# Re-paced first aggregation: adjacency-scatter and row-gather interleave built from one shared order list, with the DRAM clearing of the adjacency buffer spread over the plain groups

A Trainium2 kernel in raw Bass, reviewed for correctness before it was run.

## The reference

~~~python
import numpy as np
import jax
import jax.numpy as jnp
def _softmax(x, axis=-1):
    return jax.nn.softmax(x, axis=axis)
def _gelu(x):
    return jax.nn.gelu(x, approximate=True)
def _silu(x):
    return jax.nn.silu(x)
def _sigmoid(x):
    return jax.nn.sigmoid(x)
def _layernorm(x, axis=-1, eps=1e-05):
    m = jnp.mean(x, axis=axis, keepdims=True)
    v = jnp.var(x, axis=axis, keepdims=True)
    return (x - m) / jnp.sqrt(v + eps)
def _scatter_add(tgt, idx, src, axis=0):
    return tgt.at[idx].add(src)
def _segment_sum(src, seg, n):
    return jax.ops.segment_sum(src, seg, n)
kernel_name = 'mk_gnn_preln_d4_gnn_r8_c96fd2'
def setup_inputs(seed: int=0):
    np.random.seed(seed)
    _w = jnp.asarray
    def _rec_inputs():
        import jax
        import jax.numpy as jnp
        _gk = jax.random.key(seed)
        x = -0.0001006 + 1 * jax.random.normal(jax.random.fold_in(_gk, 1), (12500, 96), jnp.float32)
        src = jax.random.randint(jax.random.fold_in(_gk, 2), (200000,), 0, 12500, jnp.int32)
        dst = jax.random.randint(jax.random.fold_in(_gk, 3), (200000,), 0, 12500, jnp.int32)
        _o = jnp.argsort(dst, stable=True)
        src = src[_o]
        dst = dst[_o]
        edge_attr_96 = jax.random.uniform(jax.random.fold_in(_gk, 12), (200000, 96), jnp.float32, 0.0, 1.11111)
        return (x, src, dst, edge_attr_96)
    x, src, dst, edge_attr_96 = _rec_inputs()
    def _L0_gnn_setup():
        import jax, jax.numpy as jnp
        import numpy as np
        N_NODES = 6250
        N_EDGES = 100000
        D = 96
        DEPTH = 2
        key = jax.random.key(seed)
        ks = jax.random.split(key, 8)
        scale = 1.0 / np.sqrt(D)
        x = jax.random.normal(ks[0], (N_NODES, D), dtype=jnp.float32)
        W0 = jax.random.normal(ks[1], (DEPTH, D, D), dtype=jnp.float32) * scale
        b0 = jnp.zeros((DEPTH, D), dtype=jnp.float32)
        W1 = jax.random.normal(ks[2], (DEPTH, D, D), dtype=jnp.float32) * scale
        b1 = jnp.zeros((DEPTH, D), dtype=jnp.float32)
        W2 = jax.random.normal(ks[3], (DEPTH, 2 * D, D), dtype=jnp.float32) * (1.0 / np.sqrt(2 * D))
        b2 = jnp.zeros((DEPTH, D), dtype=jnp.float32)
        edge_src = jax.random.randint(ks[4], (N_EDGES,), 0, N_NODES, dtype=jnp.int64 if jax.config.jax_enable_x64 else jnp.int32)
        edge_dst = jnp.sort(jax.random.randint(ks[5], (N_EDGES,), 0, N_NODES, dtype=jnp.int64 if jax.config.jax_enable_x64 else jnp.int32))
        return {'x': x, 'W0': W0, 'b0': b0, 'W1': W1, 'b1': b1, 'W2': W2, 'b2': b2, 'edge_src': edge_src, 'edge_dst': edge_dst}
    _L0_gnn_all = _L0_gnn_setup()
    _L0_gnn_in = {k: v for k, v in _L0_gnn_all.items() if k in ('W0', 'b0', 'W1', 'b1', 'W2', 'b2')}
    del _L0_gnn_all
    def _L1_gnn_setup():
        import jax, jax.numpy as jnp
        import numpy as np
        N_NODES = 6250
        N_EDGES = 100000
        D_IN = 96
        D_OUT = 96
        key = jax.random.key(seed)
        k1, k2, k3, k4 = jax.random.split(key, 4)
        x = jax.random.normal(k1, (N_NODES, D_IN), dtype=jnp.float32)
        edge_index = jax.random.randint(k2, (2, N_EDGES), 0, N_NODES, dtype=jnp.int64)
        W = jax.random.normal(k3, (D_IN, D_OUT), dtype=jnp.float32) * (1.0 / np.sqrt(D_IN))
        b = jax.random.normal(k4, (D_OUT,), dtype=jnp.float32) * 0.01
        return {'x': x, 'edge_index': edge_index, 'W': W, 'b': b}
    _L1_gnn_all = _L1_gnn_setup()
    _L1_gnn_in = {k: v for k, v in _L1_gnn_all.items() if k in ('W', 'b')}
    del _L1_gnn_all
    def _L2_gnn_setup():
        import jax, jax.numpy as jnp
        import numpy as np
        N_NODES = 6250
        N_EDGES = 100000
        D_IN = 96
        D_HID = 96
        D_OUT = 96
        def gcn_conv(x, W, b, src, dst, num_nodes):
            deg = jax.ops.segment_sum(jnp.ones_like(dst, dtype=x.dtype), dst, num_segments=num_nodes)
            dinv = jnp.where(deg > 0, jax.lax.rsqrt(deg), 0.0)
            norm = dinv[src] * dinv[dst]
            h = x @ W
            msg = h[src] * norm[:, None]
            out = jax.ops.segment_sum(msg, dst, num_segments=num_nodes)
            return out + b
        key = jax.random.key(seed)
        ks = jax.random.split(key, 8)
        x = jax.random.normal(ks[0], (N_NODES, D_IN), dtype=jnp.float32)
        edge_index = jax.random.randint(ks[1], (2, N_EDGES), 0, N_NODES, dtype=jnp.int64)
        s_in = 1.0 / np.sqrt(D_IN)
        s_h = 1.0 / np.sqrt(D_HID)
        W1 = jax.random.normal(ks[2], (D_IN, D_HID), dtype=jnp.float32) * s_in
        b1 = jnp.zeros((D_HID,), dtype=jnp.float32)
        W2 = jax.random.normal(ks[3], (D_HID, D_HID), dtype=jnp.float32) * s_h
        b2 = jnp.zeros((D_HID,), dtype=jnp.float32)
        W3 = jax.random.normal(ks[4], (D_HID, D_OUT), dtype=jnp.float32) * s_h
        b3 = jnp.zeros((D_OUT,), dtype=jnp.float32)
        return {'x': x, 'edge_index': edge_index, 'W1': W1, 'b1': b1, 'W2': W2, 'b2': b2, 'W3': W3, 'b3': b3}
    _L2_gnn_all = _L2_gnn_setup()
    _L2_gnn_in = {k: v for k, v in _L2_gnn_all.items() if k in ('W1', 'b1', 'W2', 'b2', 'W3', 'b3')}
    del _L2_gnn_all
    def _L3_gnn_setup():
        import jax, jax.numpy as jnp
        import numpy as np
        N_NODES = 6250
        N_EDGES = 100000
        D = 96
        EDGE_DROP = 0.1
        key = jax.random.key(seed)
        ks = jax.random.split(key, 12)
        d2 = 2 * D
        s1 = 1.0 / np.sqrt(d2)
        s2 = 1.0 / np.sqrt(D)
        h = jax.random.normal(ks[0], (N_NODES, D), dtype=jnp.float32)
        src = jax.random.randint(ks[1], (N_EDGES,), 0, N_NODES, dtype=jnp.int32)
        dst = jax.random.randint(ks[2], (N_EDGES,), 0, N_NODES, dtype=jnp.int32)
        Wm1 = jax.random.uniform(ks[3], (d2, D), jnp.float32, -s1, s1)
        bm1 = jnp.zeros((D,), jnp.float32)
        Wm2 = jax.random.uniform(ks[4], (D, D), jnp.float32, -s2, s2)
        bm2 = jnp.zeros((D,), jnp.float32)
        Wu1 = jax.random.uniform(ks[5], (d2, D), jnp.float32, -s1, s1)
        bu1 = jnp.zeros((D,), jnp.float32)
        Wu2 = jax.random.uniform(ks[6], (D, D), jnp.float32, -s2, s2)
        bu2 = jnp.zeros((D,), jnp.float32)
        keep = 1.0 - EDGE_DROP
        drop_mask = (jax.random.uniform(ks[7], (N_EDGES, D)) < keep).astype(jnp.float32) / keep
        return {'h': h, 'Wm1': Wm1, 'bm1': bm1, 'Wm2': Wm2, 'bm2': bm2, 'Wu1': Wu1, 'bu1': bu1, 'Wu2': Wu2, 'bu2': bu2, 'drop_mask': drop_mask, 'src': src, 'dst': dst}
    _L3_gnn_all = _L3_gnn_setup()
    _L3_gnn_in = {k: v for k, v in _L3_gnn_all.items() if k in ('Wm1', 'bm1', 'Wm2', 'bm2', 'Wu1', 'bu1', 'Wu2', 'bu2')}
    del _L3_gnn_all
    return {'x': x, 'src': src, 'dst': dst, 'edge_attr_96': edge_attr_96, 'L0_gnn_W0': _L0_gnn_in['W0'], 'L0_gnn_b0': _L0_gnn_in['b0'], 'L0_gnn_W1': _L0_gnn_in['W1'], 'L0_gnn_b1': _L0_gnn_in['b1'], 'L0_gnn_W2': _L0_gnn_in['W2'], 'L0_gnn_b2': _L0_gnn_in['b2'], 'L1_gnn_W': _L1_gnn_in['W'], 'L1_gnn_b': _L1_gnn_in['b'], 'L2_gnn_W1': _L2_gnn_in['W1'], 'L2_gnn_b1': _L2_gnn_in['b1'], 'L2_gnn_W2': _L2_gnn_in['W2'], 'L2_gnn_b2': _L2_gnn_in['b2'], 'L2_gnn_W3': _L2_gnn_in['W3'], 'L2_gnn_b3': _L2_gnn_in['b3'], 'L3_gnn_Wm1': _L3_gnn_in['Wm1'], 'L3_gnn_bm1': _L3_gnn_in['bm1'], 'L3_gnn_Wm2': _L3_gnn_in['Wm2'], 'L3_gnn_bm2': _L3_gnn_in['bm2'], 'L3_gnn_Wu1': _L3_gnn_in['Wu1'], 'L3_gnn_bu1': _L3_gnn_in['bu1'], 'L3_gnn_Wu2': _L3_gnn_in['Wu2'], 'L3_gnn_bu2': _L3_gnn_in['bu2']}
def reference(x, src, dst, edge_attr_96, L0_gnn_W0, L0_gnn_b0, L0_gnn_W1, L0_gnn_b1, L0_gnn_W2, L0_gnn_b2, L1_gnn_W, L1_gnn_b, L2_gnn_W1, L2_gnn_b1, L2_gnn_W2, L2_gnn_b2, L2_gnn_W3, L2_gnn_b3, L3_gnn_Wm1, L3_gnn_bm1, L3_gnn_Wm2, L3_gnn_bm2, L3_gnn_Wu1, L3_gnn_bu1, L3_gnn_Wu2, L3_gnn_bu2):
    import jax
    import jax.numpy as jnp
    def _L0_gnn_ref(x, W0, b0, W1, b1, W2, b2, edge_src, edge_dst):
        import jax, jax.numpy as jnp
        import numpy as np
        N_NODES = 6250
        N_EDGES = 100000
        D = 96
        DEPTH = 2
        n = x.shape[0]
        depth = W0.shape[0]
        for i in range(depth):
            h_self = x @ W1[i] + b1[i]
            h_nb = x @ W0[i] + b0[i]
            agg = jax.ops.segment_sum(h_nb[edge_src], edge_dst, num_segments=n)
            x = jnp.concatenate([h_self, agg], axis=-1) @ W2[i] + b2[i]
            x = x / jnp.std(x, axis=-1, ddof=1, keepdims=True)
        return x
    def _L1_gnn_ref(x, edge_index, W, b):
        import jax, jax.numpy as jnp
        import numpy as np
        N_NODES = 6250
        N_EDGES = 100000
        D_IN = 96
        D_OUT = 96
        num_nodes = x.shape[0]
        src, dst = (edge_index[0], edge_index[1])
        messages = x[src] @ W + b
        out = jax.ops.segment_sum(messages, dst, num_segments=num_nodes)
        deg = jax.ops.segment_sum(jnp.ones((dst.shape[0],), dtype=x.dtype), dst, num_segments=num_nodes)
        deg = jnp.clip(deg, 1.0, None)
        return out / deg[:, None]
    def _L2_gnn_ref(x, edge_index, W1, b1, W2, b2, W3, b3):
        import jax, jax.numpy as jnp
        import numpy as np
        N_NODES = 6250
        N_EDGES = 100000
        D_IN = 96
        D_HID = 96
        D_OUT = 96
        def gcn_conv(x, W, b, src, dst, num_nodes):
            deg = jax.ops.segment_sum(jnp.ones_like(dst, dtype=x.dtype), dst, num_segments=num_nodes)
            dinv = jnp.where(deg > 0, jax.lax.rsqrt(deg), 0.0)
            norm = dinv[src] * dinv[dst]
            h = x @ W
            msg = h[src] * norm[:, None]
            out = jax.ops.segment_sum(msg, dst, num_segments=num_nodes)
            return out + b
        num_nodes = x.shape[0]
        loop = jnp.arange(num_nodes, dtype=edge_index.dtype)
        src = jnp.concatenate([edge_index[0], loop])
        dst = jnp.concatenate([edge_index[1], loop])
        h = gcn_conv(x, W1, b1, src, dst, num_nodes)
        h = jax.nn.relu(h)
        h = gcn_conv(h, W2, b2, src, dst, num_nodes)
        h = jax.nn.relu(h)
        return gcn_conv(h, W3, b3, src, dst, num_nodes)
    def _L3_gnn_ref(h, Wm1, bm1, Wm2, bm2, Wu1, bu1, Wu2, bu2, drop_mask, src, dst):
        import jax, jax.numpy as jnp
        import numpy as np
        N_NODES = 6250
        N_EDGES = 100000
        D = 96
        EDGE_DROP = 0.1
        n = h.shape[0]
        e = jnp.concatenate([h[src], h[dst]], axis=-1)
        e = jax.nn.relu(e @ Wm1 + bm1) @ Wm2 + bm2
        e = e * drop_mask
        m = jax.ops.segment_sum(e, dst, num_segments=n)
        z = jnp.concatenate([h, m], axis=-1)
        h_new = jax.nn.relu(z @ Wu1 + bu1) @ Wu2 + bu2
        return h_new
    edge_index = jnp.stack([src, dst])
    h = jnp.maximum(_layernorm(x, axis=-1), 0.0)
    x = x + _L0_gnn_ref(h, L0_gnn_W0, L0_gnn_b0, L0_gnn_W1, L0_gnn_b1, L0_gnn_W2, L0_gnn_b2, src, dst)
    h = jnp.maximum(_layernorm(x, axis=-1), 0.0)
    x = x + _L1_gnn_ref(h, edge_index, L1_gnn_W, L1_gnn_b)
    h = jnp.maximum(_layernorm(x, axis=-1), 0.0)
    x = x + _L2_gnn_ref(h, edge_index, L2_gnn_W1, L2_gnn_b1, L2_gnn_W2, L2_gnn_b2, L2_gnn_W3, L2_gnn_b3)
    h = jnp.maximum(_layernorm(x, axis=-1), 0.0)
    x = x + _L3_gnn_ref(h, L3_gnn_Wm1, L3_gnn_bm1, L3_gnn_Wm2, L3_gnn_bm2, L3_gnn_Wu1, L3_gnn_bu1, L3_gnn_Wu2, L3_gnn_bu2, edge_attr_96, src, dst)
    return x
_drawn_inputs = setup_inputs
def setup_inputs(seed=0):
    import zlib
    import numpy as np
    out = dict(_drawn_inputs(seed))
    spreads = {'L0_gnn_b0': (0.0, 0.1),
     'L0_gnn_b1': (0.0, 0.585),
     'L0_gnn_b2': (0.0, 0.443),
     'L2_gnn_b1': (0.0, 0.272),
     'L2_gnn_b2': (0.0, 0.1),
     'L2_gnn_b3': (0.0, 0.1),
     'L3_gnn_bm1': (0.0, 0.1),
     'L3_gnn_bm2': (0.0, 0.1),
     'L3_gnn_bu1': (0.0, 0.33),
     'L3_gnn_bu2': (0.0, 0.1)}
    factors = {'L1_gnn_b': 8.0}
    for name, (base, spread) in spreads.items():
        noise = np.random.default_rng([zlib.crc32(name.encode()), seed]).standard_normal(out[name].shape)
        drawn = base * np.exp(spread * noise) if base else spread * noise
        out[name] = jnp.asarray(drawn.astype(out[name].dtype))
    for name, factor in factors.items():
        out[name] = (out[name] * factor).astype(out[name].dtype)
    return out
~~~

## The kernel before

This version passed the check below.

Parts that the change does not touch are left out, as marked.

~~~python
from contextlib import ExitStack
import concourse.bass as bass
from concourse import mybir
F32 = mybir.dt.float32
I32 = mybir.dt.int32
I16 = mybir.dt.int16
BF16 = mybir.dt.bfloat16
ALU = mybir.AluOpType
ACT = mybir.ActivationFunctionType
AX = mybir.AxisListType.X
N, D = 12500, 96
E = 200000
NP, NJ = 125, 100
CH = 10
PAIRS = NJ // CH // 2
P = 128
TPG = 8
GE = P * TPG
GROUPS = -(-E // GE)
LAST = E - GE
MASKED = (GROUPS * GE - E) // TPG
WIN = 128
EXTRA = (N - 1) // WIN
DG = GROUPS // 2
DT = DG * TPG
DB = 50
MB, MR = 7, DT // 7
AC = 5
ACW = NJ // AC * WIN
KW = GE + 2 * P
FAR = -1.0e6
EPS = 1e-5
SETUP_ROWS = 10
SETUP_EXTRA = SETUP_ROWS + 4 + 16 + 4
SETUP_TURNED = SETUP_EXTRA + 3
SETUP_KEYS = SETUP_TURNED + 6 + 1 + 4
SETUP_PLACES = SETUP_KEYS + 16
SETUP_ADDR = SETUP_PLACES + 9
SETUP_DONE = SETUP_ADDR + 7 + 2
DEGREES = SETUP_DONE + 4
def build(nc, t, out):
    ctx = ExitStack()
    with ctx:
        def sb(name, shape, dt=F32):
            return ctx.enter_context(nc.sbuf_tensor(name, shape, dt))
        def sem(name):
            return ctx.enter_context(nc.semaphore(name))
        def dram(name, shape):
            return nc.dram_tensor(name, shape, F32, kind="Internal").ap()
        table = dram("table", (N, D))
        qtable = dram("qtable", (N + WIN, D))
        degs = dram("degs", (1, N))
        table_rows = table.rearrange("(p j) f -> p (j f)", j=NJ)
        q_rows = qtable[0:N, :].rearrange("(p j) f -> p (j f)", j=NJ)
        x_node_rows = t["x"].rearrange("(p j) f -> p (j f)", j=NJ)
        xres = dram("xres", (N, D)).rearrange("(p j) f -> p (j f)", j=NJ)
        keys = dram("keys", (1, DT * P + 2 * P))
        amat = nc.dram_tensor("amat", (DB * P * NJ * WIN, 1), BF16, kind="Internal").ap()
        amat_rows = amat.rearrange("(r n) a -> r (n a)", n=NJ * WIN)
        out_rows = out.rearrange("(p j) f -> p (j f)", j=NJ)
        AGG = sb("AGG", [D + 1, N + WIN])
        PARTS = sb("PARTS", [P, NJ * 3 * D], BF16)
        SRC = sb("SRC", [P, GROUPS * TPG], I32)
        REL = sb("REL", [P, GROUPS * TPG])
        G = sb("G", [P, 2, TPG, D + 1])
        IDX = sb("IDX", [P, 2, TPG], I32)
        QW = sb("QW", [P, 2, D])
        work = sb("work", [P, 11720])
        CW = CH * D
        XC = work[:, 0:CW]
        SQ = work[:, CW:2 * CW]
        H = [work[:, (2 + k) * CW:(3 + k) * CW] for k in range(2)]
        SW = CH * NP
        AGS = [work[0:D + 1, 4 * CW + k * SW:4 * CW + (k + 1) * SW] for k in range(2)]
        HTS = [work[0:D + 1, 4 * CW + (2 + k) * SW:4 * CW + (3 + k) * SW] for k in range(2)]
        QB = G[:, :, :, :].rearrange("p k i f -> p (k i f)")[:, 0:CW]
        R1 = work[:, 8840:9800]
        XL = [work[:, 9800 + k * CW:9800 + (k + 1) * CW] for k in range(2)]
        AB = [work[:, a:a + ACW // 2].bitcast(BF16) for a in (2048, 3328, 4608, 8840, 10120)]
        DSB = work[:, 5888:5888 + 3 * D]
        KB = [work[:, 8840 + k * KW:8840 + (k + 1) * KW] for k in range(2)]
        JUNK = work[:, 2048:2048 + 3 * P // 2].bitcast(BF16)
        ZERO = work[:, 5408:5408 + ACW // 4].bitcast(BF16)
        OH = [work[:, k * TPG * WIN:(k + 1) * TPG * WIN].rearrange("p (i w) -> p i w", i=TPG) for k in range(2)]
        ATTR = [work[:, 2048 + k * TPG * D:2048 + (k + 1) * TPG * D] for k in range(2)]
        OHT = work[:, 3584:3584 + GE]
        MSG = work[:, 4608:4608 + TPG * D].rearrange("p (i f) -> p i f", i=TPG)
        PRE = work[:, 5376:5376 + TPG * D].rearrange("p (i f) -> p i f", i=TPG)
        RT = work[0:D + 1, 4 * CW + 2 * SW:4 * CW + 2 * SW + GE]
        DSTI = work[:, 0:GROUPS * TPG].bitcast(I32)
        XTAB = work[:, 1600:1600 + 3 * GROUPS].rearrange("p (c g) -> p c g", c=3)
        XEQ = work[:, 2200:2200 + GROUPS]
        XM = work[:, 2400:2400 + GROUPS]
        XD = work[:, 2600:2600 + 4 * P].rearrange("p (c k) -> p c k", c=4)
        WR = work[:, 4 * CW:4 * CW + 11 * D].rearrange("p (c f) -> p c f", c=11)
        WTR = work[:, 4 * CW + 11 * D:4 * CW + 11 * D + 4 * P].rearrange("p (c k) -> p c k", c=4)
        MS, MD, MF0, MF1, MF2, MF3 = (work[:, 6300 + k * MB * P:6300 + (k + 1) * MB * P] for k in range(6))
        MT = work[:, 2048:2048 + 2 * DT].rearrange("p (c t) -> p c t", c=2)
        IOI = work[:, 3200:3200 + GROUPS + 1].bitcast(I32)
# ... lines 100 to 103 left out
        IOF = sb("IOF", [P, GROUPS])
        PCOL = sb("PCOL", [P, 1])
        SHIFT = sb("SHIFT", [P, P])
        XREL = sb("XREL", [P, TPG])
# ... lines 108 to 110 left out
        XI = sb("XI", [1, 3 * P], I32)
        NX = sb("NX", [1, 1], I32)
        DEG = sb("DEG", [P, NJ])
        DINV = sb("DINV", [P, NJ])
        RDEG = sb("RDEG", [P, NJ])
# ... lines 116 to 119 left out
        KEYC = sb("KEYC", [P, DT])
        ADDR = sb("ADDR", [P, DT], I32)
        MULT = sb("MULT", [P, DT])
        SIDX = sb("SIDX", [P, 2, TPG], I32)
        SVAL = sb("SVAL", [P, 2, TPG], BF16)
        FAST = sb("FAST", [1, 1], I32)
        okrow = sb("okrow", [1, 8])
        W = sb("W", [P, 18 * D])
        BASE_I, LAST_I = rowi[:, 0:GROUPS], rowi[:, GROUPS:2 * GROUPS]
        C_ROW, CX_ROW, BASE_F, NE_ROW = (rowf[:, k * GROUPS:(k + 1) * GROUPS] for k in range(4))
        def wt(k, rows=D + 1, n=1):
            return W[0:rows, k * D:(k + n) * D]
        w_self, w_nb = [wt(0), wt(1)], [wt(2), wt(3)]
        w_l1 = wt(4)
# ... lines 134 to 140 left out
        PS = ctx.enter_context(nc.psum_tensor("PS", [P, 8, 512], F32))
# ... lines 142 to 217 left out
        TURN_B, Q_B, PRE_B, OUT_B = (0, 4), (2, 3), (5, 6), (1, 7)
        EWIN = PS[0:D, OUT_B[0], 4 * D:4 * D + WIN]
        HE = GE // 2
        PHASES = ["in", "l0a", "l0b", "l1", "l2a", "l2b", "l2c"]
        NCH = NJ // CH
        NONE = "the tables are built on the chip from destinations in range"
        def cols(view, j0, n=CH):
            return view[:, 0:N].rearrange("f (p j) -> f j p", j=NJ)[:, bass.ds(j0, n), :]
        def c3(ap):
            return ap[0:NP, :].rearrange("p (j f) -> p j f", f=D)
        def banks(b):
            return PS[0:NP, b:b + 2, 0:5 * D].rearrange("p b (j f) -> p b j f", f=D)
        def c4(ap):
            return ap[0:NP, :].rearrange("p (b j f) -> p b j f", b=2, f=D)
        def per_block(v):
            return v.rearrange("p (b j) -> p b j", b=2).unsqueeze(3).to_broadcast([NP, 2, 5, D])
        def per_block3(v):
            return v.unsqueeze(2).to_broadcast([NP, CH, D])
        def load(eng, etype, ap, hi):
            return nc.values_load(ap, engines=[etype], min_val=0, max_val=hi,
                                  skip_runtime_bounds_check_because=NONE)
        block = ctx.enter_context(nc.Block())
        ET = mybir.EngineType
        @block.sync
        def _(sp):
# ... lines 243 to 277 left out
            for k, name in enumerate(("L2_gnn_b1", "L2_gnn_b2", "L2_gnn_b3")):
                sp.dma_start(b_l2[k], row(t[name]).to_broadcast([P, D])).then_inc(s_w, 16)
            stores = [0]
            def node_stores(phase):
# ... lines 282 to 295 left out
            for at in (0, P + DT * P):
                sp.dma_start(keys[:, at:at + P], mones[:, :]).then_inc(s_key, 16)
            sp.dma_start(keys[0, P:P + DT * P].rearrange("(b r e) -> r b e", b=MB, e=P),
                         MF1[0:MR, :].rearrange("r (b e) -> r b e", b=MB)).then_inc(s_key, 16)
# ... lines 300 to 303 left out
            sp.wait_ge(n_lo, 2 + NCH)
            with sp.Fori(0, DG // 2) as i:
                for k in range(2):
                    sp.wait_ge(s_cnt, i * 16 + (8 * k + 8))
                    sp.dma_start(KB[k], keys[:, bass.ds((i * 2 + k) * GE, KW)].to_broadcast([P, KW])
                                 ).then_inc(s_kb[k], 16)
            sp.wait_ge(a_acc, 2 + GROUPS)
# ... lines 311 to 317 left out
            for phase in range(1, 6):
                node_stores(phase)
                b0 = (phase - 1) * DB
                with sp.If(fast > 0):
                    sp.wait_ge(n_lo, 2 + (phase + 1) * NCH)
                    sp.wait_ge(n_tr, 2 + NCH * max(0, phase - 2))
                    sp.wait_ge(s_scat, 16 * DT)
                    with sp.Fori(0, DB) as d:
                        for m in range(AC):
                            sp.wait_ge(d_mm, d * AC + (b0 * AC + m + 1))
                            sp.dma_start(AB[m], amat_rows[bass.ds(d * P, P), m * ACW:(m + 1) * ACW]
                                         ).then_inc(d_ld[m], 16)
            with sp.Fori(0, PAIRS) as i:
# ... lines 331 to 342 left out
            def attributes(row):
                return t["edge_attr_96"][bass.ds(row, GE), :].rearrange("(p i) f -> p (i f)", i=TPG)
            def edge_loads(g, row, k):
                sp.wait_ge(e_sum, g + 1)
# ... lines 347 to 370 left out
        def _(pool):
# ... lines 372 to 381 left out
            pool.memset(ident[:, :], 0.0).then_inc(s_const, 1)
            pool.wait_ge(s_const, 10)
            pool.affine_select(out=ident[:, :], in_=ident[:, :], compare_op=ALU.not_equal, fill=1.0,
                               base=0, pattern=[[-1, P]], channel_multiplier=1).then_inc(s_const, 1)
            pool.wait_ge(s_dv, SETUP_ADDR)
            pool.tensor_tensor(ADDR[:, :], MT[:, 0, :].bitcast(I32), MT[:, 1, :].bitcast(I32), ALU.add
                               ).then_inc(s_addr, 1)
            pool.wait_ge(s_ready, 1)
            n_extra = load(pool, ET.Pool, NX[0:1, 0:1], EXTRA)
            def gather(k, i, done):
                pool.indirect_dma_start(G[:, k, i, 0:D], None, table,
                                        bass.IndirectOffsetOnAxis(ap=IDX[:, k, i:i + 1], axis=0)).then_inc(done, 16)
            def group(k, when, idx, done):
                pool.wait_ge(idx, when)
                pool.nop(nofuse=True)
                for i in range(TPG):
                    gather(k, i, done)
            def extras(a):
                with pool.If(n_extra > 0):
                    with pool.Fori(0, EXTRA) as j:
                        group(0, j + (a * EXTRA + 1), x_idx, x_rows[a // 4])
            def first_aggregation():
                pool.wait_ge(n_st, 2 + NCH)
                pool.nop(nofuse=True)
                with pool.Fori(0, 25) as i:
                    for k in range(2):
                        group(k, i * 2 + (k + 1), a_idx, a_rows[0][k])
                def mixed(i, groups, eights):
                    gathers = [(g, n) for g in range(groups) for n in range(TPG)]
                    at = 0
                    for e in range(eights):
                        for n in range(TPG):
                            for _ in range(1 + (n % 2 == 0)) if gathers else ():
                                if at < len(gathers):
                                    g, m = gathers[at]
                                    if m == 0:
                                        pool.wait_ge(a_idx, i * 6 + (51 + g))
                                        pool.nop(nofuse=True)
                                    gather(g % 2, m, a_rows[0][g % 2])
                                    at += 1
                            if n == 0:
                                pool.wait_ge(s_fill, i * 4 + (e + 1))
                                pool.nop(nofuse=True)
                            if e or n:
                                pool.wait_ge(s_scat, i * (16 * TPG * 4) + 16 * (e * TPG + n))
                                pool.nop(nofuse=True)
                            pool.indirect_dma_start(
                                amat, bass.IndirectOffsetOnAxis(ap=SIDX[:, e % 2, n:n + 1], axis=0),
                                SVAL[:, e % 2, n:n + 1], None).then_inc(s_scat, 16)
                    while at < len(gathers):
                        g, m = gathers[at]
                        if m == 0:
                            pool.wait_ge(a_idx, i * 6 + (51 + g))
                            pool.nop(nofuse=True)
                        gather(g % 2, m, a_rows[0][g % 2])
                        at += 1
                    pool.wait_ge(s_scat, i * (16 * TPG * 4) + 16 * eights * TPG)
                    pool.nop(nofuse=True)
                pool.wait_ge(s_zero, 16 * DB)
                pool.nop(nofuse=True)
                with pool.Fori(0, 24) as i:
                    mixed(i, 6, 4)
                mixed(24, 2, 2)
                extras(0)
            def aggregation(a):
                pool.wait_ge(n_st, 2 + (a + 1) * NCH)
                pool.nop(nofuse=True)
                with pool.If(fast > 0):
                    with pool.Fori(0, DG // 2) as i:
                        for k in range(2):
                            group(k, i * 2 + ((a - 1) * DG + k + 1), f_idx, f_rows[k])
                with pool.Else():
                    with pool.Fori(0, GROUPS // 2) as i:
                        for k in range(2):
                            group(k, i * 2 + (a * GROUPS + k + 1), a_idx, a_rows[a // 4][k])
                    extras(a)
            def edge_network():
                pool.wait_ge(n_st, 2 + 7 * NCH)
                pool.nop(nofuse=True)
                with pool.Fori(0, GROUPS // 2) as i:
                    for k in range(2):
                        group(k, i * 2 + (k + 1), e_idx, e_rows[k])
                extras(6)
            loads = [0]
            def node(phase):
                name = PHASES[phase] if phase < 7 else "fin"
                h0 = phase * NCH
                src = {"in": x_node_rows, "l0b": x_node_rows, "l1": xres, "l2c": xres, "fin": xres}.get(name)
                def load_x(c, k):
                    pool.wait_ge(n_st, c + (h0 + 1))
                    pool.nop(nofuse=True)
                    pool.dma_start(XL[k][0:NP, :], src[:, bass.ds(c * CW, CW)]).then_inc(n_xl[k], 16)
                def split(c, k):
                    if name == "fin":
                        return
                    parts = PARTS[0:NP, bass.ds(c * (3 * CW), 3 * CW)].rearrange("p (j m f) -> p j m f", m=3, f=D)
                    pool.wait_ge(n_hi, c + (h0 + 1))
                    pool.wait_ge(n_lo, c + (h0 + 2))
                    pool.nop(nofuse=True)
                    pool.tensor_tensor(c3(R1), c3(H[k]), parts[:, :, 0, :], ALU.subtract).then_inc(n_r1, 1)
                    pool.wait_ge(n_mid, c + (h0 + 1))
                    pool.nop(nofuse=True)
                    pool.tensor_tensor(parts[:, :, 2, :], c3(R1), parts[:, :, 1, :], ALU.subtract).then_inc(n_lo, 1)
                if src is None:
                    with pool.Fori(0, PAIRS) as i:
                        for k in range(2):
                            split(i * 2 + k, k)
                    return
                if phase > 1 and name != "fin":
                    with pool.If(fast > 0):
                        pool.wait_ge(d_add, 1 + (phase - 1) * DB)
                load_x(0, 0)
                with pool.Fori(0, PAIRS - 1) as i:
                    for k in range(2):
                        load_x(i * 2 + k + 1, 1 - k)
                        split(i * 2 + k, k)
                load_x(NCH - 1, 1)
                split(NCH - 2, 0)
                split(NCH - 1, 1)
            pool.sem_inc(n_lo, 2)
            node(0)
            first_aggregation()
            pool.wait_ge(s_fast, 1)
            fast = load(pool, ET.Pool, FAST[0:1, 0:1], 1)
            for a in range(1, 6):
                node(a)
                aggregation(a)
            node(6)
            edge_network()
            node(7)
        @block.scalar
        def _(act):
            act.sem_inc(n_ev, 1)
            act.sem_inc(n_rel, 1)
            act.sem_inc(n_hts, 1)
            act.wait_ge(s_const, 11)
            act.wait_ge(s_zmem, 1)
            zeros = ZERO.unsqueeze(1).to_broadcast([P, 2 * AC, ACW // 2])
            with act.Fori(0, DB) as d:
                act.dma_start(amat_rows[bass.ds(d * P, P), :].rearrange("p (m n) -> p m n", m=2 * AC), zeros
                              ).then_inc(s_zero, 16)
            count = {"xc": 0, "ev": 0, "uns": 0}
            def aggregated(a):
                if a == 0:
                    act.wait_ge(a_acc, 2 + GROUPS)
                    with act.If(n_extra > 0):
                        act.wait_ge(x_acc, 1 + EXTRA)
                else:
                    with act.If(fast > 0):
                        act.wait_ge(f_acc, 2 + a * DG)
                        act.wait_ge(d_add, 1 + a * DB)
                    with act.Else():
                        act.wait_ge(a_acc, 2 + (a + 1) * GROUPS)
                        with act.If(n_extra > 0):
                            act.wait_ge(x_acc, 1 + (a + 1) * EXTRA)
            def node(phase):
                name = PHASES[phase]
                stats = {"in": 1, "l0a": 1, "l0b": 2, "l1": 1, "l2a": 0, "l2b": 0, "l2c": 1}[name]
                turn = name in ("l1", "l2a", "l2b", "l2c")
                unsplit = name in ("l0a", "l0b")
                clear = name in ("l0a", "l0b", "l2c")
                xc0, ev0, uns0, q0, h0 = count["xc"], count["ev"], count["uns"], (phase - 1) * NCH, phase * NCH
                def stage(c, k):
                    if name == "in":
                        return
                    act.wait_ge(n_out, c + (q0 + 1))
                    act.nop(nofuse=True)
                    act.activation(AGS[k].rearrange("f (j p) -> f j p", j=CH), cols(AGG, c * CH), ACT.Copy
                                   ).then_inc(n_ags, 1)
                    if clear:
                        act.wait_ge(n_ags, c + (q0 + 1))
                        act.nop(nofuse=True)
                        act.activation(cols(AGG[0:D], c * CH), zcol[0:D, 0:1].unsqueeze(2).to_broadcast([D, CH, NP]),
                                       ACT.Copy).then_inc(n_cleared, 1)
                    if unsplit:
                        stage_input(c + (uns0 + 1), k)
                def step(c, k):
                    for s in range(stats):
# ... lines 560 to 562 left out
                        act.wait_ge(n_var, v)
                        if name == "l0a" or (name == "l0b" and s == 0):
                            act.activation(st[2][0:NP, 0:CH], st[1][0:NP, 0:CH], ACT.Sqrt, bias=0.0,
                                           scale=1.0 / (D - 1)).then_inc(n_sd, 1)
                        else:
                            act.activation(st[2][0:NP, 0:CH], st[1][0:NP, 0:CH], ACT.Sqrt, bias=epsc[0:NP, 0:1],
                                           scale=1.0 / D).then_inc(n_sd, 1)
                    parts = PARTS[0:NP, bass.ds(c * (3 * CW), 3 * CW)].rearrange("p (j m f) -> p j m f", m=3, f=D)
                    act.wait_ge(n_h, c + (h0 + 1))
                    act.nop(nofuse=True)
                    act.activation(parts[:, :, 0, :], c3(H[k]), ACT.Copy).then_inc(n_hi, 1)
                    act.wait_ge(n_r1, c + (h0 + 1))
                    act.nop(nofuse=True)
                    act.activation(parts[:, :, 1, :], c3(R1), ACT.Copy).then_inc(n_mid, 1)
                    if turn:
                        act.wait_ge(n_tr, c + (ev0 + 3))
                        if name == "l2c":
                            hs = HTS[k][0:D, :].rearrange("f (j p) -> f j p", j=CH)
                            act.wait_ge(n_pqc, c + 1)
                            dst = [hs[:, 0:4, :], hs[:, 4:8, :], hs[:, 8:10, :]]
                        else:
                            dst = [cols(AGG[0:D], c * CH + b, n) for b, n in ((0, 4), (4, 4), (8, 2))]
                        act.nop(nofuse=True)
                        for b, n in ((0, 4), (1, 4), (2, 2)):
                            last = act.activation(dst[b], PS[0:D, 4 + b, 0:n * NP].rearrange(
                                "f (j p) -> f j p", j=n), ACT.Copy)
                        last.then_inc(n_ev, 1)
                stage(0, 0)
                with act.Fori(0, PAIRS - 1) as i:
                    for k in range(2):
                        stage(i * 2 + k + 1, 1 - k)
                        step(i * 2 + k, k)
                stage(NCH - 1, 1)
                step(NCH - 2, 0)
                step(NCH - 1, 1)
                count["xc"] += stats * NCH
                count["ev"] += NCH * turn
                count["uns"] += NCH * unsplit
            def stage_input(v, k):
                act.wait_ge(n_uns, v)
                for b, n in ((0, 4), (1, 4), (2, 2)):
                    last = act.activation(HTS[k][0:D, 4 * b * NP:(4 * b + n) * NP], PS[0:D, 4 + b, 0:n * NP], ACT.Copy)
                last.then_inc(n_hts, 1)
            def index(g, k, when, used, done, first=0):
                act.wait_ge(used, when)
                act.nop(nofuse=True)
                act.activation(IDX[:, k, :], SRC[:, bass.ds(g * TPG + first * TPG, TPG)], ACT.Copy).then_inc(done, 1)
            def first_indices():
                with act.Fori(0, 25) as i:
                    for k in range(2):
                        index(i * 2 + k, k, i * 2 + (k + 1), a_sum, a_idx)
                def fill(s, k, landed):
                    act.wait_ge(s_cnt, s * TPG + 24)
                    if landed is not None:
                        act.wait_ge(s_scat, landed)
                    act.nop(nofuse=True)
                    act.activation(SIDX[:, k, :].bitcast(I16), ADDR[:, bass.ds(s * TPG, TPG)].bitcast(I16), ACT.Copy)
                    act.activation(SVAL[:, k, :], MULT[:, bass.ds(s * TPG, TPG)], ACT.Copy).then_inc(s_fill, 1)
                def mixed(i, groups, eights):
                    order = [("g", 0), ("s", 0), ("g", 1), ("s", 1), ("g", 2), ("s", 2), ("g", 3), ("g", 4), ("s", 3),
                             ("g", 5)]
                    for kind, n in order:
                        if kind == "g" and n < groups:
                            index(i * 6 + (50 + n), n % 2, i * 6 + (51 + n), a_sum, a_idx)
                        if kind == "s" and n < eights:
                            fill(i * 4 + n, n % 2, None if n == 0 else i * (64 * TPG) + (16 if n == 1 else
                                                                                      16 * TPG * (n - 1)))
                act.wait_ge(s_addr, 1)
                with act.Fori(0, 24) as i:
                    mixed(i, 6, 4)
                mixed(24, 2, 2)
            def indices(a):
                with act.Fori(0, GROUPS // 2) as i:
                    for k in range(2):
                        index(i * 2 + k, k, i * 2 + (a * GROUPS + k + 1), a_sum, a_idx)
            def beside_dense(a):
                g0, b0 = (a - 1) * DG, (a - 1) * DB
                def copy_sums(d):
                    act.wait_ge(d_mm, d * AC + (b0 + 2) * AC)
                    act.activation(DSB, PS[:, 2, 0:3 * D], ACT.Copy).then_inc(d_cp, 1)
                for k in range(2):
                    index(k, k, g0 + k + 1, f_sum, f_idx, first=DG)
                with act.Fori(0, DG // 2 - 1) as i:
                    copy_sums(i)
                    for k in range(2):
                        index(i * 2 + (k + 2), k, i * 2 + (g0 + k + 3), f_sum, f_idx, first=DG)
                copy_sums(DG // 2 - 1)
                copy_sums(DG // 2)
            def copy_turned(when, turned, done):
                act.wait_ge(turned, when)
                for b in range(2):
                    last = act.activation(OHT[:, b * HE:(b + 1) * HE], PS[:, TURN_B[b], :], ACT.Copy)
                last.then_inc(done, 1)
            def relu(v, pre, done):
                for b in range(2):
                    act.wait_ge(pre, v + (b + 1))
                    act.activation(RT[0:D, b * HE:(b + 1) * HE], PS[0:D, PRE_B[b], :], ACT.Relu,
                                   bias=bcols[:, 0:1]).then_inc(done, 1)
            def edge_network():
                index(0, 0, 2, e_sum, e_idx)
                index(1, 1, 2, e_sum, e_idx)
                copy_turned(1, e_turn, e_oht)
                with act.Fori(0, GROUPS // 2 - 1) as i:
                    for k in range(2):
                        g = i * 2 + k
                        relu(g * 2, e_pre, e_rel)
                        index(g + 2, k, g * 2 + 2, e_add, e_idx)
                        copy_turned(g + 2, e_turn, e_oht)
                relu(GROUPS * 2 - 4, e_pre, e_rel)
                copy_turned(GROUPS, e_turn, e_oht)
                relu(GROUPS * 2 - 2, e_pre, e_rel)
            def extras(a):
                with act.If(n_extra > 0):
                    if a < 6:
                        act.wait_ge(a_sum, 2 + (a + 1) * GROUPS)
                    else:
                        act.wait_ge(e_sum, 2 + GROUPS)
                    with act.Fori(0, EXTRA) as j:
                        act.wait_ge(x_acc, j + (a * EXTRA + 1))
                        g = load(act, ET.Activation, XI[0:1, bass.ds(j, 1)], GROUPS - 1)
                        act.nop(nofuse=True)
                        act.activation(IDX[:, 0, :], SRC[:, bass.ds(g * TPG, TPG)], ACT.Copy).then_inc(x_idx, 1)
                        if a == 6:
# ... lines 686 to 720 left out
        def _(dve):
            dve.sem_inc(n_read, 2)
            dve.sem_inc(a_acc, 2)
            dve.memset(ZERO, 0.0).then_inc(s_zmem, 1)
            dve.sem_inc(x_acc, 1)
            dve.sem_inc(n_pqc, 2)
# ... lines 727 to 740 left out
            link(dve.tensor_tensor(LAST_I, LAST_I, BASE_I, ALU.subtract))
            link(dve.tensor_scalar(LAST_I, LAST_I, WIN.bit_length() - 1, None, ALU.arith_shift_right))
            link(dve.tensor_copy(NE_ROW, LAST_I))
            link(dve.tensor_tensor_scan(C_ROW, ones[0:1, 0:1].to_broadcast([1, GROUPS]), NE_ROW, 0.0,
# ... lines 745 to 837 left out
            def node(phase):
# ... lines 839 to 846 left out
                def chunk(i, k):
# ... lines 848 to 870 left out
                    def h_free():
                        dve.wait_ge(n_st, c + (h0 + 1))
                        dve.wait_ge(n_tr, c + (tr0 + 1) if turn else tr0 + 2)
                        dve.wait_ge(n_lo, c + (h0 + 1) if name != "fin" else h0 + 2)
                    inv = st[3][0:NP, 0:CH]
                    xk = XL[k][0:NP, :]
# ... lines 877 to 939 left out
            def accumulate(rows, base, sums):
                window = AGG[0:rows, bass.ds(base, WIN)]
                return dve.tensor_tensor(window, window, sums, ALU.add)
            def hidden_sum(k, v, q2e, done):
                for b in range(2):
                    dve.wait_ge(q2e, v + (b + 1))
                    dve.tensor_tensor(PRE[:, 4 * b:4 * b + 4, :],
                                      PS[:, Q_B[b], 0:4 * D].rearrange("p (i f) -> p i f", f=D),
                                      G[:, k, 4 * b:4 * b + 4, 0:D], ALU.add).then_inc(done, 1)
            def messages(k, v, outs, done):
                for b in range(2):
                    dve.wait_ge(outs, v + (b + 1))
                    dve.tensor_tensor(MSG[:, 4 * b:4 * b + 4, :],
                                      PS[:, OUT_B[b], 0:4 * D].rearrange("p (i f) -> p i f", f=D),
                                      ATTR[k][:, 4 * b * D:4 * (b + 1) * D].rearrange("p (i f) -> p i f", f=D),
                                      ALU.mult).then_inc(done, 1)
            def ready(a):
                dve.wait_ge(n_st, 2 + (a + 1) * NCH)
# ... lines 958 to 960 left out
                if a:
                    dve.wait_ge(n_cleared, {1: 1, 2: 2, 6: 3}.get(a, 2) * NCH)
            def make(g, k, when, used, done, first=0):
                dve.wait_ge(used, when)
                one_hot(OH[k], REL[:, bass.ds(g * TPG + first * TPG, TPG)]).then_inc(done, 1)
            def add(g, k, v, sums, accs, rows, net=False, first=0, dense=None):
                base = load(dve, ET.DVE, BASE_I[0:1, bass.ds(g + first, 1)], N - 1)
                dve.wait_ge(sums, v + 3)
                dve.wait_ge(accs, v + 2)
                if dense is not None:
                    dve.wait_ge(d_add, dense)
                accumulate(rows, base, EWIN if net else PS[0:rows, k, 0:WIN]).then_inc(accs, 1)
            def extras(a, rows, net=False):
                with dve.If(n_extra > 0):
                    with dve.Fori(0, EXTRA) as j:
# ... lines 976 to 988 left out
                        dve.wait_ge(x_sum, v)
                        accumulate(rows, base, EWIN if net else PS[0:rows, 0, 0:WIN]).then_inc(x_acc, 1)
                    dve.wait_ge(x_acc, (a + 1) * EXTRA + 1)
            def first_aggregation():
# ... lines 993 to 1016 left out
            def aggregation(a):
                ready(a)
                with dve.If(fast > 0):
                    g0, b0 = (a - 1) * DG, (a - 1) * DB
                    def add_block(d, v):
# ... lines 1022 to 1025 left out
                        dve.tensor_tensor(block_cols, block_cols, PS[0:D, 3, 0:WIN], ALU.add).then_inc(d_add, 1)
                    def pair(i, last=False):
                        g = i * 2
                        add(g, 0, g + g0, f_sum, f_acc, D, first=DG, dense=i + (b0 + 1))
# ... lines 1030 to 1104 left out
        def _(pe):
# ... lines 1106 to 1133 left out
            def node(phase):
# ... lines 1135 to 1212 left out
                count["uns"] += NCH * (name in ("l0a", "l0b", "fin"))
            def window_sums(k, rows, done):
                for i in range(TPG):
                    last = pe.matmul(PS[0:rows, k, 0:WIN], G[:, k, i, 0:rows], OH[k][:, i, :],
                                     start=(i == 0), stop=(i == TPG - 1))
                last.then_inc(done, 1)
            def turn_one_hots(k, done):
                for i in range(TPG):
                    last = pe.transpose(PS[:, TURN_B[i // 4], (i % 4) * P:(i % 4 + 1) * P], OH[k][:, i, :],
                                        ident[:, :])
                last.then_inc(done, 1)
            def q_to_edges(k, done):
                for i in range(TPG):
                    last = pe.matmul(PS[:, Q_B[i // 4], (i % 4) * D:(i % 4 + 1) * D], OHT[:, i * P:(i + 1) * P],
                                     QW[:, k, :], start=True, stop=True)
                    if i % 4 == 3:
                        last.then_inc(done, 1)
            def turn_hidden(v, added, done):
                for i in range(TPG):
                    if i % 4 == 0:
# ... lines 1233 to 1235 left out
                    if i % 4 == 3:
                        last.then_inc(done, 1)
            def edge_out(v, rel, done):
                for b in range(2):
                    pe.wait_ge(rel, v + (b + 1))
                    for i in range(4 * b, 4 * b + 4):
                        last = pe.matmul(PS[:, OUT_B[b], (i % 4) * D:(i % 4 + 1) * D], RT[:, i * P:(i + 1) * P],
                                         w_m2, start=True, stop=True)
                    last.then_inc(done, 1)
            def message_sums(k, v, msg, done):
                for i in range(TPG):
                    if i % 4 == 0:
                        pe.wait_ge(msg, v + (i // 4 + 1))
                    last = pe.matmul(EWIN, MSG[:, i, :], OH[k][:, i, :], start=(i == 0), stop=(i == TPG - 1))
                last.then_inc(done, 1)
            def group(k, v, landed, rows_sem, oh, sums, accs, rows):
                pe.wait_ge(oh, v + 1)
# ... lines 1253 to 1299 left out
            def edge_network():
                def q_part(g, k, pair):
                    pe.wait_ge(e_oht, g + 1)
                    pe.wait_ge(e_q[k], pair * 16 + 16)
                    q_to_edges(k, e_q2e)
                def group(g, k, pair, last=False):
                    turn_hidden(g * 2, e_add, e_pre)
                    if not last:
# ... lines 1308 to 1347 left out
_INS = ["x", "src", "dst", "edge_attr_96", "L0_gnn_W0", "L0_gnn_b0", "L0_gnn_W1", "L0_gnn_b1", "L0_gnn_W2",
# ... lines 1349 to 1351 left out
def kernel(**inputs):
# ... lines 1353 to 1358 left out
    for name in _INS:
        a = _np.ascontiguousarray(inputs[name])
        arrays[f"in_{name}_dram"] = a
        tensors[name] = nc.dram_tensor(f"in_{name}_dram", a.shape, _mybir.dt.from_np(a.dtype),
                                       kind="ExternalInput").ap()
    out = nc.dram_tensor("out_0_dram", (N, D), F32, kind="ExternalOutput").ap()
# ... lines 1365 to 1368 left out
~~~

## The change

The first aggregation also builds the dense adjacency buffer `amat`, so its gathers and scatters share the Pool queue. The change derives one order from `mixed_order`, used by both Pool and ScalarE, and starts the mixed part after 34 plain groups instead of 50, with 10 groups and 6 eights of scatters per trip. Only 14 of the 50 clearing DMAs are issued up front. The other 36 are issued between the index copies of the plain groups, so that they compete less with the early loads.

~~~diff
--- before.py
+++ after.py
@@ -37,8 +37,18 @@
 SETUP_PLACES = SETUP_KEYS + 16
 SETUP_ADDR = SETUP_PLACES + 9
 SETUP_DONE = SETUP_ADDR + 7 + 2
 DEGREES = SETUP_DONE + 4
+EARLY, PLAIN = 14, 34
+MG, ME, MIXED = 10, 6, 16
+def mixed_order(groups, eights):
+    order, done = [], 0
+    for n in range(eights * TPG):
+        order.append(("scatter", n))
+        upto = -(-(n + 1) * groups // eights)
+        order += [("gather", m) for m in range(done, upto)]
+        done = upto
+    return order
 def build(nc, t, out):
     ctx = ExitStack()
     with ctx:
         def sb(name, shape, dt=F32):
@@ -402,47 +412,37 @@
                         group(0, j + (a * EXTRA + 1), x_idx, x_rows[a // 4])
             def first_aggregation():
                 pool.wait_ge(n_st, 2 + NCH)
                 pool.nop(nofuse=True)
-                with pool.Fori(0, 25) as i:
+                with pool.Fori(0, PLAIN // 2) as i:
                     for k in range(2):
                         group(k, i * 2 + (k + 1), a_idx, a_rows[0][k])
                 def mixed(i, groups, eights):
-                    gathers = [(g, n) for g in range(groups) for n in range(TPG)]
-                    at = 0
-                    for e in range(eights):
-                        for n in range(TPG):
-                            for _ in range(1 + (n % 2 == 0)) if gathers else ():
-                                if at < len(gathers):
-                                    g, m = gathers[at]
-                                    if m == 0:
-                                        pool.wait_ge(a_idx, i * 6 + (51 + g))
-                                        pool.nop(nofuse=True)
-                                    gather(g % 2, m, a_rows[0][g % 2])
-                                    at += 1
-                            if n == 0:
-                                pool.wait_ge(s_fill, i * 4 + (e + 1))
+                    for kind, n in mixed_order(groups, eights):
+                        if kind == "gather":
+                            g = n // TPG
+                            if n % TPG == 0:
+                                pool.wait_ge(a_idx, i * MG + (PLAIN + g + 1))
                                 pool.nop(nofuse=True)
-                            if e or n:
-                                pool.wait_ge(s_scat, i * (16 * TPG * 4) + 16 * (e * TPG + n))
+                            gather(g % 2, n % TPG, a_rows[0][g % 2])
+                        else:
+                            e = n // TPG
+                            if n % TPG == 0:
+                                pool.wait_ge(s_fill, i * ME + (e + 1))
+                                pool.nop(nofuse=True)
+                            if n:
+                                pool.wait_ge(s_scat, i * (16 * TPG * ME) + 16 * n)
                                 pool.nop(nofuse=True)
                             pool.indirect_dma_start(
-                                amat, bass.IndirectOffsetOnAxis(ap=SIDX[:, e % 2, n:n + 1], axis=0),
-                                SVAL[:, e % 2, n:n + 1], None).then_inc(s_scat, 16)
-                    while at < len(gathers):
-                        g, m = gathers[at]
-                        if m == 0:
-                            pool.wait_ge(a_idx, i * 6 + (51 + g))
-                            pool.nop(nofuse=True)
-                        gather(g % 2, m, a_rows[0][g % 2])
-                        at += 1
-                    pool.wait_ge(s_scat, i * (16 * TPG * 4) + 16 * eights * TPG)
+                                amat, bass.IndirectOffsetOnAxis(ap=SIDX[:, e % 2, n % TPG:n % TPG + 1], axis=0),
+                                SVAL[:, e % 2, n % TPG:n % TPG + 1], None).then_inc(s_scat, 16)
+                    pool.wait_ge(s_scat, i * (16 * TPG * ME) + 16 * TPG * eights)
                     pool.nop(nofuse=True)
                 pool.wait_ge(s_zero, 16 * DB)
                 pool.nop(nofuse=True)
-                with pool.Fori(0, 24) as i:
-                    mixed(i, 6, 4)
-                mixed(24, 2, 2)
+                with pool.Fori(0, MIXED) as i:
+                    mixed(i, MG, ME)
+                mixed(MIXED, GROUPS - PLAIN - MIXED * MG, DG - MIXED * ME)
                 extras(0)
             def aggregation(a):
                 pool.wait_ge(n_st, 2 + (a + 1) * NCH)
                 pool.nop(nofuse=True)
@@ -515,12 +515,13 @@
             act.sem_inc(n_rel, 1)
             act.sem_inc(n_hts, 1)
             act.wait_ge(s_const, 11)
             act.wait_ge(s_zmem, 1)
-            zeros = ZERO.unsqueeze(1).to_broadcast([P, 2 * AC, ACW // 2])
-            with act.Fori(0, DB) as d:
-                act.dma_start(amat_rows[bass.ds(d * P, P), :].rearrange("p (m n) -> p m n", m=2 * AC), zeros
-                              ).then_inc(s_zero, 16)
+            def clear_block(d):
+                act.dma_start(amat_rows[bass.ds(d * P, P), :].rearrange("p (m n) -> p m n", m=2 * AC),
+                              ZERO.unsqueeze(1).to_broadcast([P, 2 * AC, ACW // 2])).then_inc(s_zero, 16)
+            with act.Fori(0, EARLY) as d:
+                clear_block(d)
             count = {"xc": 0, "ev": 0, "uns": 0}
             def aggregated(a):
                 if a == 0:
                     act.wait_ge(a_acc, 2 + GROUPS)
@@ -607,31 +608,35 @@
                 act.wait_ge(used, when)
                 act.nop(nofuse=True)
                 act.activation(IDX[:, k, :], SRC[:, bass.ds(g * TPG + first * TPG, TPG)], ACT.Copy).then_inc(done, 1)
             def first_indices():
-                with act.Fori(0, 25) as i:
-                    for k in range(2):
-                        index(i * 2 + k, k, i * 2 + (k + 1), a_sum, a_idx)
+                for lo, hi, clear in ((0, (DB - EARLY) // 4, True), ((DB - EARLY) // 4, PLAIN // 2, False)):
+                    with act.Fori(lo, hi) as i:
+                        for k in range(2):
+                            index(i * 2 + k, k, i * 2 + (k + 1), a_sum, a_idx)
+                            for n in range(2 * clear):
+                                clear_block(i * 4 + (EARLY + 2 * k + n))
                 def fill(s, k, landed):
                     act.wait_ge(s_cnt, s * TPG + 24)
                     if landed is not None:
                         act.wait_ge(s_scat, landed)
                     act.nop(nofuse=True)
                     act.activation(SIDX[:, k, :].bitcast(I16), ADDR[:, bass.ds(s * TPG, TPG)].bitcast(I16), ACT.Copy)
                     act.activation(SVAL[:, k, :], MULT[:, bass.ds(s * TPG, TPG)], ACT.Copy).then_inc(s_fill, 1)
                 def mixed(i, groups, eights):
-                    order = [("g", 0), ("s", 0), ("g", 1), ("s", 1), ("g", 2), ("s", 2), ("g", 3), ("g", 4), ("s", 3),
-                             ("g", 5)]
-                    for kind, n in order:
-                        if kind == "g" and n < groups:
-                            index(i * 6 + (50 + n), n % 2, i * 6 + (51 + n), a_sum, a_idx)
-                        if kind == "s" and n < eights:
-                            fill(i * 4 + n, n % 2, None if n == 0 else i * (64 * TPG) + (16 if n == 1 else
-                                                                                      16 * TPG * (n - 1)))
+                    index(i * MG + PLAIN, 0, i * MG + (PLAIN + 1), a_sum, a_idx)
+                    for kind, n in mixed_order(groups, eights):
+                        if kind == "gather" and n % TPG == 0 and n:
+                            g = n // TPG
+                            index(i * MG + (PLAIN + g), g % 2, i * MG + (PLAIN + g + 1), a_sum, a_idx)
+                        if kind == "scatter" and n % TPG == 0:
+                            e = n // TPG
+                            fill(i * ME + e, e % 2, None if e == 0 else i * (16 * TPG * ME) + (
+                                16 if e == 1 else 16 * TPG * (e - 1)))
                 act.wait_ge(s_addr, 1)
-                with act.Fori(0, 24) as i:
-                    mixed(i, 6, 4)
-                mixed(24, 2, 2)
+                with act.Fori(0, MIXED) as i:
+                    mixed(i, MG, ME)
+                mixed(MIXED, GROUPS - PLAIN - MIXED * MG, DG - MIXED * ME)
             def indices(a):
                 with act.Fori(0, GROUPS // 2) as i:
                     for k in range(2):
                         index(i * 2 + k, k, i * 2 + (a * GROUPS + k + 1), a_sum, a_idx)
~~~

## The check

The check is the build for the chip, then a run in the instruction-level simulator with its race detector on. The run must end, and the outputs must be finite and agree with the reference within bounds. The ways it can end:

A. it passes
B. a data race: two accesses to the same memory (SBUF, PSUM or DRAM) that nothing orders, a PSUM bank conflict among them
C. a semaphore race: a wait that different increments can meet, or an increment or clear that is not ordered with a wait and can change what the wait sees
D. deadlock or hang: instructions wait on each other for ever, whether the build finds the cycle, the simulator stops, or the run times out
E. NaN or inf turns up in an output or on the way
F. wrong values: finite, but they differ from the reference by more than the check allows
G. a read of memory that was never written or still holds another tile's data, or an access out of bounds
H. the build refuses the kernel: no space, an operand or instruction that the hardware rules do not allow, or a check of the builder such as low-precision accumulation
I. the chip stops the program with an error

## The review, before the run

**Totals.** `GROUPS` is 196 and `DG` is 98.
- Plain 34 + 16·10 = 194, and the tail takes 2 groups. Eights are 16·6 = 96, and the tail takes 2.
- `mixed_order(10, 6)` yields 48 scatters, and its last `upto` is ceil(48·10/6) = 80 gathers. `mixed_order(2, 2)` yields 16 and 16.
- `s_scat` ends at 16·768 + 256 = 12544 = 16·`DT`, which is the value sync waits for.
- `PLAIN` and `MG` are even, so `g % 2` keeps the buffer parity. `ME` is even, so `e % 2` does too.

**Clears.** Blocks 0..13 go early. Trips 0..8 issue `i * 4 + (EARLY + 2 * k + n)`, which covers 14..49 once each. That gives 50·16 = 800, matching `pool.wait_ge(s_zero, 16 * DB)` before any scatter. These trips need only groups below 18, so Pool cannot block them. The largest row end is 6400, the size of `amat_rows`.

**`ZERO` lifetime.** It is `work` 5408..6048. `AGS[1]`, `AB[2]`, `DSB` and `PRE` overlap it, but all belong to later phases. The first overwrite follows `act.wait_ge(a_acc, 2 + GROUPS)`. That depends on mixed gathers issued after Pool's `s_zero` wait, so the order holds transitively. No visible setup or first-aggregation buffer touches the range.

**`IDX` and `G`.** `index` for group g waits `a_sum >= g+1`, with an apparent starting value of 2, so group g-2 is summed. Pool waits `a_idx >= g+1`. Both formulas match in the plain, mixed and tail parts. Group 0 of a trip is indexed once, before the list; `and n` skips the repeat.

**`SIDX` and `SVAL`.**
- For e ≥ 2, the fill waits for eights 0..e-2 to land.
- For e = 1, it waits for scatter 0 of this trip, which Pool issues after the previous trip's full wait.
- For e = 0, `landed` is None, and slot 0 was last used by eight 4 (scatters 32..39). The preceding `index` waits for the previous trip's group 8. Its last gather, 71, comes after scatter 42, which waited for scatters 0..41. The reuse is therefore ordered.

**`s_scat` ambiguity.** Every scatter after the first in a trip waits `+ 16 * n`, and each trip ends with a full wait. Only one scatter is in flight, so no partial increments mix.

**Deadlock, the least trusted place.** `fill` waits `s_cnt >= s * TPG + 24`, while the Vector count appears to advance with the groups. At scatter 8e the gathers already issued are 0, 14, 27, 40, 54 and 67, so complete groups in the trip are 0, 1, 3, 5, 6 and 8.
- In trip 15, eights 90..95 see groups complete through 183, 184, 186, 188, 189 and 191. Each is at least 2s+1.
- In the tail, eight 96 sees 193 and eight 97 sees 194. The old version had the same two limits: its group 195 had only 6 of 8 gathers when Pool waited for eight 97.
- The new limit is slightly tighter for eight 94 (189 against 190). That still covers the pair 188/189.
- The Vector loop itself is not shown. A count that looks ahead past its own pair would break this.

ScalarE's list has each index ahead of its gathers and each fill ahead of its scatters. Its waits refer only to earlier list positions, so the two engines form no cycle.

**Build.** `Fori(9, 17)` and scaled register offsets are ordinary. Pool's body has more wait expressions (about 64 against 42), so register use is a small risk. `mixed_order` works on Python integers only.

**Numerics.** Scatter addresses, multiplicities and group order are unchanged.

Chances: A 90%, B 2%, C 1%, D 4%, E 0.5%, F 1%, G 0.5%, H 1%, I 0%.

Forecast: A

## The result

The version passed the check.

## Which parts matter

Each of these was run through the same check:

- the change without its part at lines 410 to 438 (from `gathers = [(g, n) for g in range(groups) for n in range(TPG)]`) of the kernel before: deadlocked ("DeadlockException: Deadlock detected! / simulate(): machine quiescent with 5 timeline(s) still parked — deadlock: /   core 0 I-1077: parked on SemWait { wait: SyncWait { sync_type: semaphore, id: 138, ant_name: Some("a_idx"), wait_mode: sem_ge_reg, wait_value: None, wait_reg: Some("Pool_tmp_1074") }, receive_overhead_ns: 8 }")

## Why

The change keeps two engines in step by generating both instruction streams from one list. Pool and ScalarE each walk `mixed_order(groups, eights)`, and the trip offsets in their semaphore targets come from the same `PLAIN`, `MG` and `ME`.

**The shared order.** ScalarE copies indices and fills scatter slots. Pool waits on `a_idx` and `s_fill`, then issues the DMAs. Group g's index waits for `a_sum >= g + 1`. With the starting value of 2 that the other waits imply, this means group g-2 is summed. ScalarE emits it where Pool issues that group's first gather, or before the list for group 0 of a trip, so of the two engines' work it needs only earlier list positions.

**What the run with a part left out shows.** It put the old body back into Pool's `mixed` (lines 410 to 438) while the loop bounds and ScalarE stayed new. It deadlocked, with Pool parked on `a_idx`.
- In code order, Pool finishes 34 plain groups, passes the `s_zero` wait and enters `mixed` with i = 0. Its first wait there is `pool.wait_ge(a_idx, i * 6 + (51 + g))`, which needs 51.
- ScalarE has by then raised `a_idx` to 34 and goes on to index groups 34 and 35, reaching 36. Next in its list is the fill of eight 1, which waits for `s_scat >= 16`.
- Pool issues that scatter only after its own wait. Neither can move.

The tool text names the semaphore and Pool's register wait, but neither the trip nor ScalarE's position. Those come from counting the code.

**Totals.** Groups are 34 + 16·10 + 2 = 196 and eights are 16·6 + 2 = 98. `s_scat` ends at 12544 = 16·`DT`, the value sync waits for.

**Slot reuse in `SIDX` and `SVAL`.**
- For e ≥ 2 the fill waits until eight e-2 has landed.
- For e = 1 it waits for scatter 0 of the trip, which Pool issues only after the previous trip's full wait.
- For e = 0 there is no direct wait. The index copy before it waits for group 8 of the previous trip. That group's last gather, number 71, stands after scatter 42, which waited for scatters 0 to 41. Eight 4, the last user of slot 0, is scatters 32 to 39.

An odd `ME` such as 5 would make the last eight of a trip and the first of the next share slot 0. The unguarded fill could then overwrite live indices (not run).

**Clears.** Early blocks 0 to 13 and nine trips of four cover 0 to 49 once each, which gives 800 = `16 * DB`. Pool waits for that total before any scatter, so intermediate counts do not matter. The 36 late clears divide evenly by 4. With `EARLY = 13`, one block would be left out and Pool would wait forever at 784 of 800 (not run).

**The Vector count.** `fill` waits `s_cnt >= s * TPG + 24`. The groups fully gathered when Pool reaches eight s run through at least 2s+1 in trip 15 and exactly 2s for eight 97. The old order reached the same minima. The Vector loop that raises `s_cnt` is left out, so only the passing run shows that this is enough.

**`ZERO`.** Later users overlap columns 5408 to 6048, but the visible ones belong to later phases.

The evidence does not settle how much slack remains, nor whether the clears and the new pace would matter if changed singly. Only one part was left out in a run of its own.

## On a chip

The pass says nothing about whether spreading the clears saves time on a chip. The scatters write single bf16 elements, and the Trainium skill's page "DMA: Bandwidth & Descriptors" says transfers below 512 B become read-modify-write; whether neighbouring elements written by one scatter can disturb each other on silicon is not shown, and the change leaves that exposure as it was.

## The review in hindsight

The forecast was right. The deciding step was the deadlock bullet, which counted the gathers issued before scatter 8e ("0, 14, 27, 40, 54 and 67") and compared the complete groups with what each fill was taken to need, since the Vector loop is not shown. The e = 0 slot argument through gather 71 and scatter 42 closed the one reuse that has no direct wait.

There is one real flaw. "The new limit is slightly tighter for eight 94 (189 against 190)" is incomplete. By the same count, eights 90, 91 and 92 see groups through 183, 184 and 186, against 184, 185 and 187 in the old order. All remain at least 2s+2, so the verdict does not change.

The review named deadlock as the least trusted place, and the version does deadlock when Pool's new `mixed` body is left out, though by the count on `a_idx` and `s_scat` and not on the `s_cnt` wait that the review distrusted.

## What to carry to other kernels

When two engines walk the same interleaved schedule, generate it once and derive every wait target from the same named constants. The run with Pool's old body left in deadlocked because Pool's first mixed wait kept 51 where ScalarE's list had moved to 35; the trip factors, 6 and 10, also differed. After such a re-pacing, recount the totals, the slot parity across trips, and each wait against what the partner has issued by that list position.
